# A change to a kernel

A Trainium2 kernel in raw Bass. Each change is traced through the code before it is run; then its result is given, and at the end why.

## The inputs

From the reference program:

~~~python
kernel_name = 'mk_macaron_d2_jaxref_r4_c2dba2'
~~~

The reference program's inputs, by name, type and shape:

~~~text
L0_attn_x: float32 [2, 2048, 256]
L0_attn_Wq: float32 [256, 256]
L0_attn_Wk: float32 [256, 256]
L0_attn_Wv: float32 [256, 256]
L0_attn_Wo: float32 [256, 256]
L0_attn_Wa: float32 [256, 16]
L0_attn_ba: float32 [16]
L0_attn_Wb: float32 [256, 16]
L0_attn_bb: float32 [16]
L0_attn_Wgd: float32 [256, 128]
L0_attn_Wgu: float32 [128, 256]
L0_attn_rms_w: float32 [16, 16]
L0_attn_qcw: float32 [256, 4]
L0_attn_qcb: float32 [256]
L0_attn_kcw: float32 [256, 4]
L0_attn_kcb: float32 [256]
L0_attn_vcw: float32 [256, 4]
L0_attn_vcb: float32 [256]
L0_ffn_gate_w: float32 [8, 256]
L0_ffn_gate_b: float32 [8]
L0_ffn_expert_w: float32 [8, 256, 256]
L0_ffn_expert_b: float32 [8, 256]
L1_attn_Wq: float32 [256, 256]
L1_attn_bq: float32 [256]
L1_attn_Wk: float32 [256, 256]
L1_attn_bk: float32 [256]
L1_attn_Wv: float32 [256, 256]
L1_attn_bv: float32 [256]
L1_attn_Wo: float32 [256, 256]
L1_attn_bo: float32 [256]
L1_attn_Whel: float32 [16, 64, 16]
L1_attn_bhel: float32 [16, 64]
L1_ffn_prototypes: float32 [32, 256]
L1_ffn_B: float32 [32, 16, 256]
L1_ffn_A: float32 [32, 256, 16]
L1_ffn_bias: float32 [32, 256]
L1_ffn_temp: float32 []
~~~

## The kernel

This version passes the check below. Parts that the changes do not touch are left out, as marked.

~~~python
import math
from contextlib import ExitStack
import concourse.bass as bass
from concourse import mybir
F32 = mybir.dt.float32
F16 = mybir.dt.float16
BF16 = mybir.dt.bfloat16
U32 = mybir.dt.uint32
ALU = mybir.AluOpType
ACT = mybir.ActivationFunctionType
AX = mybir.AxisListType
P = 128
# ... lines 13 to 15 left out
D = 256
CT = D // P
BLK = 512
# ... lines 19 to 23 left out
class Scope:
# ... lines 25 to 28 left out
    def __exit__(self, *error):
# ... lines 30 to 32 left out
        return self.stack.__exit__(*error)
    def sb(self, name, shape, dtype=F32):
        return self.stack.enter_context(self.nc.sbuf_tensor(f"{self.stage}_{name}", shape, dtype))
    def ps(self, name, shape, dtype=F32):
        return self.stack.enter_context(self.nc.psum_tensor(f"{self.stage}_{name}", shape, dtype))
    def sem(self, name):
        self.semaphores.append(self.nc.alloc_semaphore(f"{self.stage}_{name}"))
        return self.semaphores[-1]
def tokens(i, size=BLK):
    return bass.ds(i * size, size)
def over_tiles(ap, tiles):
    return ap.unsqueeze(1).broadcast_to([ap.shape[0], tiles, ap.shape[1]])
# ... lines 45 to 59 left out
def layer_norm(nc, c, stage, xn, sums, parts=None, x_loaded=None):
    x, mean_matrix = c["x"], c["mean_matrix"]
    SLOTS = 4
    with Scope(nc, stage) as s:
        mean = s.ps("mean", [P, 2, BLK])
        var = s.ps("var", [P, 2, BLK])
# ... lines 66 to 72 left out
        with nc.Block() as block:
# ... lines 74 to 93 left out
            def _(act):
                nc.scalar.preload_act_table_set(LOG_EXP_SET)
                for n in range(NBLK + 4):
# ... lines 97 to 109 left out
                    if n >= 4 and parts is not None:
                        m = n - 4
                        act.wait_ge(normed, (m + 1) * CT)
                        nc.scalar.activation(parts[:, 0, :, tokens(m)], xn[:, :, tokens(m)], ACT.Copy).then_inc(high_ready, 1)
# ... lines 114 to 142 left out
def gated_experts(nc, c, dram, stage, x_loaded=None):
    E = dram["gate_w"].shape[2]
    x = c["x"]
    with Scope(nc, stage) as s:
# ... lines 147 to 165 left out
        logit_sum = s.ps("logit_sum", [P, B * E])
        pre = s.ps("pre", [P, 4, BLK])
# ... lines 168 to 175 left out
        with nc.Block() as block:
            @block.sync
            def _(sp):
                for tile, table in ((gate_w, "gate_w"), (gate_b, "gate_b")):
                    sp.dma_start(tile[:], dram[table]).then_inc(tables_loaded, 16)
# ... lines 181 to 187 left out
            def _(pe):
# ... lines 189 to 193 left out
                pe.sem_inc(pre_ready, CREDIT)
# ... lines 195 to 208 left out
            def _(act):
# ... lines 210 to 213 left out
                act.sem_inc(hidden_ready, CREDIT)
                def high_weights(pair, slot):
                    act.wait_ge(expert_loaded[slot], (pair + 1) * 16)
                    act.wait_ge(pre_ready, (pair * 2 + slot + 1) * PER_EXPERT)
                    nc.scalar.activation(weights[:, slot, 0].rearrange("p t d -> p (t d)"), expert[:, slot, 0:CT * D], ACT.Copy).then_inc(high_ready, 1)
# ... lines 219 to 239 left out
            def _(dve):
                dve.wait_ge(tables_loaded, 32)
                nc.vector.tensor_reduce(pooled[:], sums[:].rearrange("p c (b n) -> p c b n", b=B), AX.X, ALU.add).then_inc(gate_step, 1)
# ... lines 243 to 248 left out
                nc.vector.scalar_tensor_tensor(logits[:], logit_sum[:].rearrange("p (b e) -> p b e", b=B), float(D) / T,
                                               over_tiles(gate_b[:], B), ALU.mult, ALU.add).then_inc(gate_step, 1)
# ... lines 251 to 261 left out
                nc.vector.tensor_reduce(total[:], chosen[:], AX.X, ALU.add).then_inc(gate_step, 1)
# ... lines 263 to 268 left out
                dve.sem_inc(added, SLOTS)
                with dve.Fori(0, E // 2) as pair:
                    for u in range(2):
                        for n in range(NBLK):
                            for o in range(CT):
# ... lines 274 to 277 left out
                                nc.vector.scalar_tensor_tensor(x[:, o, tokens(n)], hidden[:, k % SLOTS],
                                                               gate[:, b, bass.ds(pair * 2 + u, 1)], x[:, o, tokens(n)],
                                                               ALU.mult, ALU.add).then_inc(added, 1)
def prototype_mixture(nc, c, dram, stage, result=None):
# ... lines 282 to 287 left out
    with Scope(nc, stage) as s:
# ... lines 289 to 321 left out
        d2 = s.ps("d2", [P, 2, BLK])
        turned = s.ps("turned", [P, 2, BLK])
        low_sum = s.ps("low_sum", [P, 2, BLK])
        out = s.ps("out", [P, 2, BLK])
# ... lines 326 to 337 left out
        with nc.Block() as block:
            @block.sync
            def _(sp):
                for tile, table in ((proto, "proto"), (proto_rows, "proto_rows"), (temp, "temp"), (numbers, "numbers"), (down, "proto_B"),
                                    (up, "proto_A"), (bias, "proto_bias"), (spread, "proto_spread")):
                    sp.dma_start(tile[:], dram[table]).then_inc(loaded, 16)
# ... lines 344 to 420 left out
            def _(pool):
                for i, (table, parts) in enumerate(TABLES):
                    pool.wait_ge(tables_high, i + 1)
                    nc.gpsimd.tensor_tensor(parts[:, 1], table[:], parts[:, 0], ALU.subtract).then_inc(tables_rest, 1)
# ... lines 425 to 429 left out
            def _(act):
# ... lines 431 to 439 left out
                for table, parts in TABLES:
                    nc.scalar.activation(parts[:, 0], table[:], ACT.Copy).then_inc(tables_high, 1)
                nc.scalar.activation(spread_exact[:], spread[:], ACT.Copy).then_inc(tables_high, 1)
                act.wait_ge(route_step, 2 + 2 * TILES)
                nc.scalar.activation(ratio[:], gap[:], ACT.Exp).then_inc(ratio_ready, 1)
                for n in range(NBLK):
                    act.wait_ge(mix_turned_ready, n + 1)
                    nc.scalar.activation(mix_parts[:, 0, tokens(n)], mix_turned[0:NP, n % 2], ACT.Copy).then_inc(mix_high_ready, 1)
                act.sem_inc(wide_ready, AHEAD)
                with act.Fori(0, NBLK // 2) as pair:
                    for k in range(2 * RT):
# ... lines 451 to 453 left out
                        nc.scalar.activation(wide[:, k % 2], wide_sum[:, k % 2], ACT.Copy).then_inc(wide_ready, 1)
                        act.wait_ge(low_ready, count + 1 + AHEAD)
                        act.wait_ge(used, count + 1)
                        nc.scalar.activation(low_parts[:, 0, k % 4], low[:, k % 2], ACT.Copy).then_inc(low_high_ready, 1)
            @block.vector
            def _(dve):
# ... lines 460 to 471 left out
                for n in range(NBLK):
                    dve.wait_ge(d2_ready, n + 1)
                    nc.vector.tensor_scalar(dist[:, tokens(n)], d2[0:NP, n % 2], p2[:, 0:1], 0.0, ALU.add, ALU.max).then_inc(clamped_ready, 1)
# ... lines 475 to 488 left out
                nc.vector.tensor_scalar(share[:, 1], ratio[:], 1.0, None, ALU.add).then_inc(route_step, 1)
# ... lines 490 to 495 left out
                for rank in range(2):
                    nc.vector.tensor_tensor(picked[:, rank], numbers[:].unsqueeze(1).broadcast_to([P, TILES, NP]),
                                            whichf[:, :, rank:rank + 1].broadcast_to([P, TILES, NP]), ALU.is_equal).then_inc(route_step, 1)
                dve.wait_ge(route_step, done + 7)
                for rank in range(2):
                    nc.vector.tensor_tensor(picked[:, rank], picked[:, rank],
                                            share[:, rank].unsqueeze(2).broadcast_to([P, TILES, NP]), ALU.mult).then_inc(route_step, 1)
                dve.wait_ge(route_step, done + 9)
                nc.vector.tensor_tensor(picked[:, 0], picked[:, 0], picked[:, 1], ALU.add).then_inc(picked_ready, 1)
# ... lines 505 to 508 left out
                dve.sem_inc(low_ready, AHEAD)
                dve.sem_inc(used, CREDIT)
                dve.sem_inc(added, CT)
                dve.sem_inc(low_rest_ready, AHEAD)
                with dve.Fori(0, NBLK // 2) as pair:
                    for k in range(2 * RT + 1):
# ... lines 515 to 519 left out
                        if k > 0 and k % RT == 0:
                            n = pair * 2 + k // RT - 1
                            dve.wait_ge(used, (n + 1) * RT + CREDIT)
                            for o in range(CT):
                                nc.vector.tensor_tensor(x[:, o, tokens(n)], x[:, o, tokens(n)], out[:, o], ALU.add).then_inc(added, 1)
HEADS = 16
HD = D // HEADS
# ... lines 527 to 533 left out
MAX_ROW = HX + 3 * HD
V_SCALE = 16.0
PROB_SCALE = 256.0
ONES = 2 * HD
V_COLS = ONES + 1
def project_qkv(nc, c, dram, stage, xn, qk, v):
    with Scope(nc, stage) as s:
# ... lines 541 to 547 left out
        acc = s.ps("acc", [P, 4, BLK])
# ... lines 549 to 557 left out
        with nc.Block() as block:
            @block.sync
            def _(sp):
                for tile, table in ((w_qk, "att_w_qk"), (w_v, "att_w_v"), (b_qk, "att_b_qk"), (b_v, "att_b_v")):
                    sp.dma_start(tile[:], dram[table]).then_inc(loaded, 16)
                for r in range(len(steps) // HALF):
                    w, tile, n = steps[r * HALF]
                    rows = w * BH * HD + (n // HALF) * D + tile * P
# ... lines 566 to 596 left out
            def _(dve):
# ... lines 598 to 608 left out
                for i in range(N // P):
                    k = len(steps) + i
                    dve.wait_ge(acc_ready, k + 1)
                    nc.vector.tensor_tensor(v_sum[:, i % 2], acc[:, k % 4, 0:D], b_v[:], ALU.add).then_inc(v_ready, 1)
# ... lines 613 to 615 left out
                    nc.vector.tensor_scalar(columns[:, :, 0:HD], by_head, V_SCALE, None, ALU.mult).then_inc(v_step, 1)
                    dve.wait_ge(v_step, 2 * i + 1)
                    nc.vector.scalar_tensor_tensor(columns[:, :, HD:ONES], by_head, V_SCALE, columns[:, :, 0:HD],
                                                   ALU.mult, ALU.subtract).then_inc(v_step, 1)
                nc.vector.memset(v[:, :, :, ONES], V_SCALE)
def helical_features(nc, c, dram, stage, qk):
# ... lines 622 to 625 left out
    STEPS = T // BLK
# ... lines 627 to 629 left out
    with Scope(nc, stage) as s:
# ... lines 631 to 643 left out
        acc = s.ps("acc", [P, ACC, 2, BLK])
        more_squares = s.ps("more_squares", [P, 2, BLK])
# ... lines 646 to 654 left out
        def choose(row):
            at = slice(row, row + COMBOS)
            return chosen[at], c["identity"][at, at].unsqueeze(2).broadcast_to([COMBOS, COMBOS, BLK])
        with nc.Block() as block:
# ... lines 659 to 689 left out
            def _(act):
# ... lines 691 to 707 left out
                nc.scalar.activation(*choose(PART_ROWS[1]), ACT.Copy).then_inc(chosen_ready, 1)
# ... lines 709 to 714 left out
            def _(dve):
                def split_bias():
# ... lines 717 to 722 left out
                    for number, row in enumerate(PART_ROWS):
                        at = slice(row, row + COMBOS)
                        left = turned[at]
                        for part in range(number):
# ... lines 727 to 738 left out
                def square_sum(k):
# ... lines 740 to 742 left out
                    nc.vector.tensor_tensor(norm_sq[:, k % 2], more_squares[:, k % 2], squares[:, k % 2], ALU.add).then_inc(norm_ready, 1)
# ... lines 744 to 770 left out
def head_attention(nc, c, dram, stage, v):
    with Scope(nc, stage) as s:
# ... lines 773 to 784 left out
        scores = s.ps("scores", [P, 2, T // 2])
        peek = s.ps("peek", [P, 2, BLK])
        out = s.ps("out", [P, 2, BLK])
# ... lines 788 to 795 left out
        STEPS = 2 * QT
# ... lines 797 to 806 left out
        W_CREDIT, H_CREDIT, R_CREDIT, K_CREDIT, O_CREDIT = 2 * STEPS, 4, 4, 2, 2
# ... lines 808 to 815 left out
        with nc.Block() as block:
            @block.sync
            def _(sp):
                hel, dot = dram["att_hel"], dram["att_dot"]
                def load(quad, slot):
                    head = quad * SLOTS + slot
                    at_q, at_k = bass.ds(head * PAIRS, PAIRS), bass.ds(head * PAIRS + BH * PAIRS, PAIRS)
                    for parity in range(2):
                        rows = slice(parity * PAIRS, (parity + 1) * PAIRS)
                        more_rows = slice(HX + parity * PAIRS, HX + (parity + 1) * PAIRS)
                        for tile, rows_of, number, source in (
# ... lines 827 to 829 left out
                            sp.dma_start(tile[rows_of, slot, number], source).then_inc(loaded[slot], 16)
                    for part, (q_part, k_part) in enumerate(((0, 0), (0, 1), (1, 0))):
                        rows = slice(HX + part * HD, HX + (part + 1) * HD)
                        sp.dma_start(q[rows, slot, 0], dot[q_part, bass.ds(head * HD, HD)]).then_inc(loaded[slot], 16)
                        sp.dma_start(k[rows, slot, 0], dot[k_part, bass.ds(head * HD + BH * HD, HD)]).then_inc(loaded[slot], 16)
# ... lines 835 to 838 left out
                def store_out(quad, slot, half):
                    head = quad * SLOTS + slot
                    sp.wait_ge(out_copied, head * 2 + half + 1 + O_CREDIT)
                    for j in (1, 0):
                        queries = tokens(half * 2 + j)
                        for part in range(2):
                            sp.dma_start(dram["att_o"][part, bass.ds(head * HD, HD), queries], out_copy[j * WIDE + part * HD:j * WIDE + (part + 1) * HD, half]
# ... lines 846 to 867 left out
            def _(pool):
                for slot in range(SLOTS):
                    nc.gpsimd.memset(v_head[:, slot, :, V_COLS:], 0.0)
                pool.sem_inc(rest_b_ready, R_CREDIT)
# ... lines 872 to 881 left out
            def _(pe):
# ... lines 883 to 895 left out
                def score(quad, slot, step):
# ... lines 897 to 901 left out
                    for number, rows in ((1, P), (0, MAX_ROW + 1)):
                        for j in range(2):
                            mm = nc.tensor.matmul(scores[:, step % 2, tokens(j)], k[0:rows, slot, number, tile * P:(tile + 1) * P],
                                                  q[0:rows, slot, number, tokens(half * 2 + j)], start=number == 1, stop=number == 0)
# ... lines 906 to 932 left out
                pe.sem_inc(weighed, W_CREDIT)
# ... lines 934 to 944 left out
            def _(act):
# ... lines 946 to 953 left out
                def copy_out(head, half):
                    act.wait_ge(weighed, head * STEPS + (half + 1) * QT + W_CREDIT)
                    act.wait_ge(out_stored[half], head * 96 + 1)
                    nc.scalar.activation(out_copy[:, half], out[:, half], ACT.Copy).then_inc(out_copied, 1)
# ... lines 958 to 963 left out
                act.sem_inc(high_ready, H_CREDIT)
                act.sem_inc(out_copied, O_CREDIT)
# ... lines 966 to 971 left out
            def _(dve):
                def read_peeks(quad, slot, numbers):
                    head = quad * SLOTS + slot
                    for m in numbers:
# ... lines 976 to 978 left out
                        nc.vector.tensor_reduce(maxima[:, m:m + 1], peek[:, m % 2], AX.X, ALU.max).then_inc(peek_read, 1)
                def shifts(quad, slot):
                    head = quad * SLOTS + slot
                    dve.wait_ge(peek_read, (head + 1) * PEEKS + K_CREDIT)
                    nc.vector.tensor_reduce(tile_max[:], maxima[:].rearrange("p (t b) -> p t b", b=4), AX.X, ALU.max).then_inc(max_step, 1)
                def shift_rows(quad, slot, first=False):
# ... lines 985 to 989 left out
                    nc.vector.tensor_scalar(shift_row[:], out[0:QT, 0, 0:P], -LOGIT_SCALE, math.log(PROB_SCALE), ALU.mult, ALU.add
# ... lines 991 to 1010 left out
                dve.sem_inc(peek_read, K_CREDIT)
                dve.sem_inc(max_step, 1)
                dve.sem_inc(rest_a_ready, R_CREDIT)
                for half in range(2):
                    dve.sem_inc(out_stored[half], 1)
# ... lines 1016 to 1025 left out
def project_out(nc, c, dram, stage):
    x = c["x"]
    ROWS = P // BH
    with Scope(nc, stage) as s:
# ... lines 1030 to 1034 left out
        acc = s.ps("acc", [P, 2, CT, BLK])
# ... lines 1036 to 1038 left out
        with nc.Block() as block:
            @block.sync
            def _(sp):
# ... lines 1042 to 1045 left out
                for b in range(B):
                    for tile in range(CT):
                        first = b * HEADS + tile * HEADS // CT
                        sp.dma_start(inv[:, tile, b * T:(b + 1) * T],
                                     dram["att_inv"][first:first + HEADS // CT].unsqueeze(1).broadcast_to([HEADS // CT, HD, T])).then_inc(inv_loaded[b], 16)
# ... lines 1051 to 1072 left out
            def _(dve):
                def add(n):
                    for o in range(CT):
                        dve.wait_ge(acc_ready, n * CT + o + 1)
                        nc.vector.scalar_tensor_tensor(x[:, o, tokens(n)], acc[:, n % 2, o], b_o[:, o:o + 1], x[:, o, tokens(n)],
                                                       ALU.add, ALU.add).then_inc(added, 1)
# ... lines 1079 to 1081 left out
                for n in range(NBLK):
# ... lines 1083 to 1085 left out
                    nc.vector.tensor_tensor(parts[:, 0, :, tokens(n)], parts[:, 0, :, tokens(n)], parts[:, 1, :, tokens(n)], ALU.add).then_inc(whole, 1)
# ... lines 1087 to 1090 left out
                    if n >= 1:
                        add(n - 1)
                add(NBLK - 1)
def helical_attention(nc, c, dram, stage):
    dram["att_dot"] = nc.dram_tensor("att_dot", (2, 2 * BH * HD, T), F16, kind="Internal").ap()
    dram["att_hel"] = nc.dram_tensor("att_hel", (2, 2, 2 * BH * PAIRS, T), F16, kind="Internal").ap()
    dram["att_o"] = nc.dram_tensor("att_o", (2, BH * HD, T), F32, kind="Internal").ap()
# ... lines 1098 to 1113 left out
QUARTERS = 4
JQ = 16 // QUARTERS
SPAN = 64
CHUNK = 8
CHUNKS = SPAN // CHUNK
SOLVE, MIX = 0, CHUNK * CHUNK
K_IN = MIX + CHUNK * CHUNK
K_OUT = K_IN + CHUNK * HD
Q_IN = K_OUT + CHUNK * HD
DECAY = Q_IN + CHUNK * HD
RECORD = DECAY + 1
def delta_gates(nc, c, dram, stage, xn):
    with Scope(nc, stage) as s:
# ... lines 1127 to 1133 left out
        acc = s.ps("acc", [P, 2, BLK])
        acc_down = s.ps("acc_down", [P, 2, BLK])
        acc_up = s.ps("acc_up", [P, 2, CT, BLK])
        loaded, ab_sum, ab_ready, ab_clipped = s.sem("loaded"), s.sem("ab_sum"), s.sem("ab_ready"), s.sem("ab_clipped")
        down_sum, down_ready, up_sum, gate_ready, stored = s.sem("down_sum"), s.sem("down_ready"), s.sem("up_sum"), s.sem("gate_ready"), s.sem("stored")
        with nc.Block() as block:
            @block.sync
            def _(sp):
                for tile, table in ((w_ab, "delta_w_ab"), (b_ab, "delta_b_ab"), (w_down, "delta_w_down"), (w_up, "delta_w_up")):
                    sp.dma_start(tile[:], dram[table]).then_inc(loaded, 16)
# ... lines 1144 to 1193 left out
def delta_projections(nc, c, dram, stage, xn, qkv):
    with Scope(nc, stage) as s:
# ... lines 1196 to 1198 left out
        acc = s.ps("acc", [P, 4, BLK])
# ... lines 1200 to 1204 left out
        with nc.Block() as block:
# ... lines 1206 to 1222 left out
            def _(act):
# ... lines 1224 to 1230 left out
                for r in range(len(rounds)):
                    if r >= 2:
                        act.wait_ge(tap_done, (r - 1) * PER_ROUND)
                    for n in range(NBLK):
                        act.wait_ge(acc_ready, r * NBLK + n + 1)
                        at = TAPS - 1 + n % HALF * BLK
                        nc.scalar.activation(pre[:, r % 2, n // HALF, at:at + BLK], acc[:, (r * NBLK + n) % 4], ACT.Copy).then_inc(pre_ready, 1)
                        if n % HALF == HALF - 1:
# ... lines 1239 to 1241 left out
                            nc.scalar.activation(qkv[:, w, tile, b * T:(b + 1) * T], pre[:, r % 2, b, 0:T], ACT.Copy,
# ... lines 1243 to 1247 left out
            def _(dve):
                nc.vector.memset(pre[:, :, :, 0:TAPS - 1], 0.0).then_inc(zeroed, 1)
                for r, (w, tile) in enumerate(rounds):
                    for tap in range(1, TAPS):
                        for b in range(B):
# ... lines 1253 to 1257 left out
                            nc.vector.scalar_tensor_tensor(part, pre[:, r % 2, b, tap:tap + T], taps[:, w, tile, tap:tap + 1], part,
                                                           ALU.mult, ALU.add).then_inc(tap_done, 1)
def delta_normalise(nc, c, dram, stage, qkv):
    with Scope(nc, stage) as s:
# ... lines 1262 to 1264 left out
        sums = s.ps("sums", [P, 2, BLK])
# ... lines 1266 to 1316 left out
def delta_chunks(nc, c, dram, stage, number):
    PARTS = P // BH
    RUNS = T // SPAN // PARTS // 2
    N_CHUNKS = RUNS * CHUNKS
    C = CHUNK
    with Scope(nc, stage) as s:
        kq = s.sb("kq", [P, 2, RUNS, HD, SPAN])
# ... lines 1324 to 1327 left out
        terms = s.sb("terms", [P, 4, CHUNKS, C, HD])
        own_terms = s.sb("own_terms", [P, 2, CHUNKS, C, HD])
        solve_terms = s.sb("solve_terms", [P, N_CHUNKS, C - 1, C - 1])
        record = s.sb("record", [P, 2, CHUNKS, RECORD])
# ... lines 1332 to 1345 left out
        def multiply_row(engine, out, run, w, t):
            return engine.tensor_tensor(out[:, :, 0:t + w], by_token(0, run)[:, :, 0:t + w],
                                        by_token(w, run)[:, :, t].unsqueeze(2).broadcast_to([P, CHUNKS, t + w, HD]), ALU.mult)
        with nc.Block() as block:
            @block.sync
            def _(sp):
                for b in range(B):
                    for part in range(PARTS):
                        at = slice((b * PARTS + part) * HEADS, (b * PARTS + part + 1) * HEADS)
                        first = (part * 2 + number) * RUNS
                        for w, name in enumerate(("delta_k", "delta_q")):
                            sp.dma_start(kq[at, w].rearrange("p r i t -> p r (i t)"),
                                         dram[name][b, first:first + RUNS].rearrange("r (h i) t -> h r (i t)", i=HD)).then_inc(loaded, 16)
                            sp.dma_start(ab[at, w], dram["delta_ab"][b, w * HEADS:(w + 1) * HEADS, first * SPAN:(first + RUNS) * SPAN]).then_inc(loaded, 16)
                for run in range(RUNS):
# ... lines 1361 to 1363 left out
                    for b in range(B):
                        for part in range(PARTS):
                            at = slice((b * PARTS + part) * HEADS, (b * PARTS + part + 1) * HEADS)
                            sp.dma_start(dram["delta_record"][b, (part * 2 + number) * RUNS + run], record[at, run % 2].rearrange("p m e -> p (m e)")
                                         ).then_inc(stored[run % 2], 16)
                for slot in range(2):
                    sp.wait_ge(stored[slot], RUNS // 2 * B * PARTS * 16)
            @block.gpsimd
            def _(pool):
                pool.wait_ge(loaded, LOADED)
                for k, (run, w, t) in enumerate(pool_rows):
                    if k >= SLOTS:
                        pool.wait_ge(terms_read, k - SLOTS + 1)
                    multiply_row(nc.gpsimd, terms[:, k % SLOTS], run, w, t).then_inc(terms_ready, 1)
                pool.wait_ge(g_step, C + 1)
                for run in range(RUNS):
                    at = slice(run * CHUNKS, (run + 1) * CHUNKS)
                    if run >= 2:
                        pool.wait_ge(stored[run % 2], run // 2 * B * PARTS * 16)
                    for w, first, place in ((0, 0, K_IN), (1, 1, Q_IN)):
                        nc.gpsimd.tensor_tensor(record[:, run % 2, :, place:place + C * HD].rearrange("p m (t i) -> p m t i", i=HD), by_token(w, run),
                                                g[:, at, first:first + C, 0].unsqueeze(3).broadcast_to([P, CHUNKS, C, HD]), ALU.mult
                                                ).then_inc(pool_done, 1)
            @block.scalar
            def _(act):
                act.wait_ge(solve_step, SOLVED)
                for run in range(RUNS):
                    at = slice(run * CHUNKS, (run + 1) * CHUNKS)
                    if run >= 2:
                        act.wait_ge(stored[run % 2], run // 2 * B * PARTS * 16)
                    nc.scalar.activation(record[:, run % 2, :, SOLVE:SOLVE + C * C], solve[:, at].rearrange("p n t s -> p n (t s)"), ACT.Copy).then_inc(copied, 1)
                    nc.scalar.activation(record[:, run % 2, :, DECAY], g[:, at, C, 0], ACT.Copy).then_inc(copied, 1)
            @block.vector
            def _(dve):
                nc.vector.memset(g[:], 1.0).then_inc(g_step, 1)
                nc.vector.memset(gram[:], 0.0).then_inc(zeroed, 1)
                nc.vector.memset(solve[:], 0.0).then_inc(zeroed, 1)
                dve.wait_ge(loaded, LOADED)
                for t in range(C):
                    dve.wait_ge(g_step, t + 1)
                    nc.vector.tensor_tensor(g[:, :, t + 1, 0:t + 1], g[:, :, t, 0:t + 1], alpha[:, :, t].unsqueeze(2).broadcast_to([P, N_CHUNKS, t + 1]),
                                            ALU.mult).then_inc(g_step, 1)
                dve.wait_ge(zeroed, 2)
                def sum_row(out, run, w, t):
                    return nc.vector.tensor_reduce(gram[:, w, run * CHUNKS:(run + 1) * CHUNKS, t, 0:t + w], out[:, :, 0:t + w], AX.X, ALU.add)
                own = 0
                for k, row in enumerate(pool_rows):
                    dve.wait_ge(terms_ready, k + 1)
                    sum_row(terms[:, k % SLOTS], *row).then_inc(terms_read, 1)
                    if own < len(own_rows) and own * len(pool_rows) <= k * len(own_rows):
                        if own >= 2:
                            dve.wait_ge(own_read, own - 1)
                        multiply_row(nc.vector, own_terms[:, own % 2], *own_rows[own]).then_inc(own_ready, 1)
                        if own >= 1:
                            dve.wait_ge(own_ready, own)
                            sum_row(own_terms[:, (own - 1) % 2], *own_rows[own - 1]).then_inc(own_read, 1)
                        own += 1
                dve.wait_ge(own_ready, len(own_rows))
                sum_row(own_terms[:, (own - 1) % 2], *own_rows[-1]).then_inc(own_read, 1)
                dve.wait_ge(terms_read, len(pool_rows))
                dve.wait_ge(own_read, len(own_rows))
                dve.wait_ge(g_step, C + 1)
                low = gram[:, 0, :, 1:, 0:C - 1]
                nc.vector.tensor_tensor(low, low, g[:, :, 1:C, 1:C], ALU.mult).then_inc(solve_step, 1)
                nc.vector.tensor_scalar(solve[:].rearrange("p n t s -> p n (t s)")[:, :, 0:C * C:C + 1], beta, -1.0, None, ALU.mult).then_inc(solve_step, 1)
                dve.wait_ge(solve_step, 2)
                nc.vector.tensor_tensor(low, low, beta[:, :, 1:].unsqueeze(3).broadcast_to([P, N_CHUNKS, C - 1, C - 1]), ALU.mult).then_inc(solve_step, 1)
                for t in range(1, C):
                    dve.wait_ge(solve_step, 3 + 2 * (t - 1))
                    nc.vector.tensor_tensor(solve_terms[:, :, 0:t, 0:t], solve[:, :, 0:t, 0:t].rearrange("p n s c -> p n c s"),
                                            gram[:, 0, :, t, 0:t].unsqueeze(2).broadcast_to([P, N_CHUNKS, t, t]), ALU.mult).then_inc(solve_step, 1)
                    dve.wait_ge(solve_step, 3 + 2 * (t - 1) + 1)
                    nc.vector.tensor_reduce(solve[:, :, t, 0:t], solve_terms[:, :, 0:t, 0:t], AX.X, ALU.add, negate=True).then_inc(solve_step, 1)
                for run in range(RUNS):
                    at = slice(run * CHUNKS, (run + 1) * CHUNKS)
                    if run >= 2:
                        dve.wait_ge(stored[run % 2], run // 2 * B * PARTS * 16)
                    nc.vector.tensor_tensor(record[:, run % 2, :, MIX:MIX + C * C].rearrange("p m (t s) -> p m t s", s=C), gram[:, 1, at],
                                            g[:, at, 1:, 1:], ALU.mult).then_inc(dve_done, 1)
                    nc.vector.tensor_tensor(record[:, run % 2, :, K_OUT:K_OUT + C * HD].rearrange("p m (i s) -> p m i s", s=C),
                                            kq[:, 0, run].rearrange("p i (m u) -> p m i u", u=C),
                                            g[:, at, C, 1:].unsqueeze(2).broadcast_to([P, CHUNKS, HD, C]), ALU.mult).then_inc(dve_done, 1)
def delta_recurrence(nc, c, dram, stage):
    C = CHUNK
    LANES = 2
    JL = JQ // LANES
# ... lines 1450 to 1460 stand in the diff
        o_halves = s.sb("o_halves", [P, 2, JQ, C, FOLD])
        o_quarters = s.sb("o_quarters", [P, 2, JQ, C, FOLD // 2])
        o_out = s.sb("o_out", [P, 2, JQ, SPAN])
        loaded = [s.sem(f"loaded{slot}") for slot in range(2)]
# ... lines 1465 to 1470 stand in the diff
        STEP = 6
        BEFORE = STEP * CHUNKS * 2
        C0 = BEFORE + 1
        O_CREDIT = 2 * CHUNKS
        def wait_chains(queue, count):
            for lane in range(LANES):
                queue.wait_ge(chain[lane], count)
        with nc.Block() as block:
            @block.sync
            def _(sp):
                def load(pair, slot):
                    for b in range(B):
                        half = slice(b * P // B, (b + 1) * P // B)
                        chunk = bass.ds(pair * 2 + slot, 1)
                        sp.dma_start(record[half, slot].rearrange("p m e -> p (m e)"), dram["delta_record"][b, chunk].squeeze(0).unsqueeze(1)
                                     .broadcast_to([HEADS, QUARTERS, CHUNKS * RECORD])).then_inc(loaded[slot], 16)
                        sp.dma_start(vt[half, slot], dram["delta_v"][b, chunk].rearrange("r (p j) t -> (r p) (j t)", j=JQ)).then_inc(loaded[slot], 16)
                def store(pair, slot):
                    sp.wait_ge(o_ready, (pair * 2 + slot + 1) * CHUNKS + O_CREDIT)
                    for b in range(B):
                        half = slice(b * P // B, (b + 1) * P // B)
                        sp.dma_start(dram["delta_o"][b, bass.ds(pair * 2 + slot, 1)].rearrange("r (p j) t -> (r p) (j t)", j=JQ),
                                     o_out[half, slot]).then_inc(stored[slot], 16)
                for slot in range(2):
                    load(0, slot)
                with sp.Fori(1, ROUNDS // 2) as pair:
                    for slot in range(2):
                        store(pair - 1, slot)
                        load(pair, slot)
                for slot in range(2):
                    store(ROUNDS // 2 - 1, slot)
                for slot in range(2):
                    sp.wait_ge(stored[slot], ROUNDS // 2 * 32 + 32)
            @block.scalar
            def _(act):
                with act.Fori(0, ROUNDS // 2) as pair:
                    for slot in range(2):
                        act.wait_ge(loaded[slot], (pair + 1) * LOADS)
                        wait_chains(act, (pair * 2 + slot) * CHUNKS * STEP + 1)
                        for j in range(JQ):
# ... lines 1511 to 1536 stand in the diff
                            pool.wait_ge(o_ready, number + O_CREDIT - 1)
                            nc.gpsimd.tensor_tensor(o_quarters[:, m % 2], o_halves[:, m % 2, :, :, 0:FOLD // 2], o_halves[:, m % 2, :, :, FOLD // 2:],
                                                    ALU.add).then_inc(o_quarters_ready, 1)
            @block.vector
            def _(dve):
                def outputs(pair, slot, m):
                    dve.wait_ge(o_quarters_ready, (pair * 2 + slot) * CHUNKS + m + 1)
                    if m == 0:
                        dve.wait_ge(stored[slot], pair * 32 + 32)
                    nc.vector.tensor_reduce(o_out[:, slot, :, m * C:(m + 1) * C], o_quarters[:, m % 2], AX.X, ALU.add).then_inc(o_ready, 1)
                def product(out, matrix, vector, rows, columns):
                    return nc.vector.tensor_tensor(out, matrix.rearrange("p (r c) -> p r c", c=columns).unsqueeze(1).broadcast_to([P, JL, rows, columns]),
                                                   vector.unsqueeze(2).broadcast_to([P, JL, rows, columns]), ALU.mult)
                def link(slot, m, number, at):
                    table = record[:, slot, m]
                    for lane in range(LANES):
                        js = slice(lane * JL, (lane + 1) * JL)
                        dve.wait_ge(chain[lane], number * STEP + C0 + at)
                        if at == 0:
                            ins = product(terms[:, slot, m, js, :, 0:HD], table[:, K_IN:K_IN + C * HD], state[:, (m - 1) % 4, js], C, HD)
                        elif at == 1:
                            ins = nc.vector.tensor_reduce(error[:, m % 2, js], terms[:, slot, m, js], AX.X, ALU.add)
# ... lines 1559 to 1567 stand in the diff
                for lane in range(LANES):
                    dve.sem_inc(chain[lane], BEFORE)
                    dve.wait_ge(chain[lane], BEFORE)
                    nc.vector.memset(state[:, 3, lane * JL:(lane + 1) * JL], 0.0).then_inc(chain[lane], 1)
                dve.sem_inc(o_ready, O_CREDIT)
                for slot in range(2):
                    dve.sem_inc(stored[slot], 32)
                with dve.Fori(0, ROUNDS // 2) as pair:
                    for slot in range(2):
                        dve.wait_ge(v_ready, pair * 2 + slot + 1)
                        for m in range(CHUNKS):
                            number = (pair * 2 + slot) * CHUNKS + m
                            for at in range(STEP):
                                if at == 5:
                                    if m >= 1:
                                        outputs(pair, slot, m - 1)
                                    dve.wait_ge(decayed, number + 1)
                                link(slot, m, number, at)
                        outputs(pair, slot, CHUNKS - 1)
def delta_output(nc, c, dram, stage):
    x = c["x"]
    with Scope(nc, stage) as s:
        o_all = s.sb("o_all", [P, CT, N])
        gate = s.sb("gate", [P, CT, N])
        w_o = s.sb("w_o", [P, CT, D])
        rms_w = s.sb("rms_w", [P, CT])
        eps = s.sb("eps", [P, 1])
        squares = s.sb("squares", [P, 2, CT, BLK])
        log_sq = s.sb("log_sq", [P, 2, CT, BLK])
        inv = s.sb("inv", [P, 2, CT, BLK])
        sums = s.ps("sums", [P, 2, CT, BLK])
        acc = s.ps("acc", [P, 2, CT, BLK])
        tables_loaded, loaded = s.sem("tables_loaded"), [s.sem(f"loaded{b}") for b in range(B)]
        eps_ready, squares_ready, sums_ready, log_ready, inv_ready, step_done, acc_ready, added = (
            s.sem("eps_ready"), s.sem("squares_ready"), s.sem("sums_ready"), s.sem("log_ready"), s.sem("inv_ready"),
            s.sem("step_done"), s.sem("acc_ready"), s.sem("added"))
        with nc.Block() as block:
            @block.sync
            def _(sp):
                for tile, table in ((w_o, "delta_w_o"), (rms_w, "delta_rms_w")):
                    sp.dma_start(tile[:], dram[table]).then_inc(tables_loaded, 16)
                for b in range(B):
                    for tile in range(CT):
                        sp.dma_start(o_all[:, tile, b * T:(b + 1) * T].rearrange("p (r t) -> p r t", t=SPAN),
                                     dram["delta_o"][b, :, tile * P:(tile + 1) * P].rearrange("r p t -> p r t")).then_inc(loaded[b], 16)
                    sp.dma_start(gate[:, :, b * T:(b + 1) * T], dram["delta_gate"][:, :, b * T:(b + 1) * T]).then_inc(loaded[b], 16)
            @block.tensor
            def _(pe):
                pe.wait_ge(tables_loaded, 32)
                for n in range(NBLK + 1):
                    if n < NBLK:
                        pe.wait_ge(squares_ready, n + 1)
                        if n >= 2:
                            pe.wait_ge(log_ready, n - 1)
                        for tile in range(CT):
                            mm = nc.tensor.matmul(sums[:, n % 2, tile], c["head_sum"][:], squares[:, n % 2, tile], start=True, stop=True)
                        mm.then_inc(sums_ready, 1)
                    if n >= 1:
                        pe.wait_ge(step_done, n * 2 * CT)
                        if n >= 3:
                            pe.wait_ge(added, n - 2)
                        for o in range(CT):
                            for tile in range(CT):
                                mm = nc.tensor.matmul(acc[:, (n - 1) % 2, o], w_o[:, tile, o * P:(o + 1) * P], o_all[:, tile, tokens(n - 1)],
                                                      start=tile == 0, stop=tile == CT - 1)
                        mm.then_inc(acc_ready, 1)
            @block.scalar
            def _(act):
                def lengths(n):
                    act.wait_ge(sums_ready, n + 1)
                    nc.scalar.activation(log_sq[:, n % 2], sums[:, n % 2], ACT.Ln, bias=eps[:, 0:1], scale=1.0 / 16).then_inc(log_ready, 1)
                    act.wait_ge(log_ready, n + 1)
                    if n >= 2:
                        act.wait_ge(step_done, (n - 1) * 2 * CT)
                    nc.scalar.activation(inv[:, n % 2], log_sq[:, n % 2], ACT.Exp, scale=-0.5).then_inc(inv_ready, 1)
                nc.scalar.preload_act_table_set(LOG_EXP_SET)
                act.wait_ge(eps_ready, 1)
                for n in range(NBLK):
                    if n % (NBLK // B) == 0:
                        act.wait_ge(loaded[n // (NBLK // B)], 16 * (CT + 1))
# ... lines 1648 to 1654 left out
            def _(dve):
                nc.vector.memset(eps[:], RMS_EPS).then_inc(eps_ready, 1)
                dve.wait_ge(tables_loaded, 32)
                for n in range(NBLK + 1):
# ... lines 1659 to 1668 left out
                    if n >= 1:
                        dve.wait_ge(acc_ready, n)
                        nc.vector.tensor_tensor(x[:, :, tokens(n - 1)], x[:, :, tokens(n - 1)], acc[:, (n - 1) % 2], ALU.add).then_inc(added, 1)
def delta_attention(nc, c, dram, stage):
# ... lines 1673 to 1675 left out
    dram["delta_record"] = nc.dram_tensor("delta_record", (B, T // SPAN, HEADS, CHUNKS * RECORD), F32, kind="Internal").ap()
# ... lines 1677 to 1705 left out
def lay_out(inputs):
# ... lines 1707 to 1709 left out
    def helical_weights(w):
        out = np.zeros((8, HD, CT, 2, 2, QG, PAIRS), np.float32)
        for head in range(HEADS):
            tile, of_eight = divmod(head, 8)
            half, of_four = divmod(of_eight, QG)
            out[of_eight, :, tile, half, :, of_four] = w[head].reshape(PAIRS, 2, HD).transpose(2, 1, 0)
# ... lines 1716 to 1767 left out
~~~

## The check

Each version is built for the chip and then run in the instruction-level simulator with its race detector on. The run must end, and the outputs must be finite and agree with the reference within bounds. A version can fail by a data race, a semaphore race, a deadlock, NaN or inf, wrong values, a read of memory that it has not written, or a refusal by the build. The simulator fills memory that was never written with NaN and refuses most reads of bytes that still belong to an earlier tile. The race detector takes semaphore waits and drains, with what follows from them, as order. Queue order serves between TensorE's matmuls and transposes, except in the row-tile case below; on another engine it does not order a compute instruction's write after an earlier compute instruction's read, whatever the distance. It also counts as data races, when nothing orders them, two engines on one PSUM bank and 32-partition quadrant, reads included; two matmuls from different row tiles of one tiling mode into one bank and quadrant; and two Pool instructions in which different Q7 cores both read or both write the same 16 partitions, the cores being counted from each operand's start partition. A wait on an engine's compute instruction covers its earlier compute instructions. Most reads of SBUF or PSUM bytes last written under another tensor's name are refused, padding included.

## Change 1, to the kernel above

~~~diff
--- before.py
+++ after.py
@@ -1450,11 +1450,14 @@
     with Scope(nc, stage) as s:
         record = s.sb("record", [P, 2, CHUNKS, RECORD])
         vt = s.sb("vt", [P, 2, JQ, SPAN])
-        state = s.sb("state", [P, 4, JQ, HD])
+        banks = s.ps("banks", [P, 7, BLK])
+        state = banks[:, 0:4, 0:JQ * HD].rearrange("p n (j i) -> p n j i", j=JQ)
+        state_copy = s.sb("state_copy", [P, 4, JQ, HD])
         terms = s.sb("terms", [P, 2, CHUNKS, JQ, C, HD + 1])
-        error = s.sb("error", [P, 2, JQ, C])
+        error = banks[:, 4, 0:2 * JQ * C].rearrange("p (n j c) -> p n j c", n=2, j=JQ)
         u_terms = s.sb("u_terms", [P, 2, JQ, C, C])
-        u = s.sb("u", [P, 4, JQ, C])
+        u = banks[:, 5:7, 0:JQ * C].rearrange("p n (j c) -> p n j c", j=JQ)
+        u_copy = s.sb("u_copy", [P, 4, JQ, C])
         s_terms = s.sb("s_terms", [P, 2, JQ, HD, C + 1])
         o_terms = s.sb("o_terms", [P, 2, JQ, C, HD + C])
         FOLD = (HD + C) // 2
@@ -1465,6 +1468,7 @@
         stored = [s.sem(f"stored{slot}") for slot in range(2)]
         o_halves_ready, o_quarters_ready = s.sem("o_halves_ready"), s.sem("o_quarters_ready")
         chain = [s.sem(f"chain{lane}") for lane in range(LANES)]
+        state_copied, u_copied = s.sem("state_copied"), s.sem("u_copied")
         v_ready, decayed, o_terms_ready, o_ready = s.sem("v_ready"), s.sem("decayed"), s.sem("o_terms_ready"), s.sem("o_ready")
         ROUNDS = T // SPAN
         LOADS = 3 * B * 16 - B * 16
@@ -1511,26 +1515,32 @@
                             ins = nc.scalar.activation(terms[:, slot, :, j, :, HD], vt[:, slot, j].rearrange("p (m t) -> p m t", t=C), ACT.Copy)
                         ins.then_inc(v_ready, 1)
                         for m in range(CHUNKS):
-                            wait_chains(act, ((pair * 2 + slot) * CHUNKS + m) * STEP + C0)
+                            wait_chains(act, ((pair * 2 + slot) * CHUNKS + m) * STEP + C0 + 1)
                             nc.scalar.activation(s_terms[:, m % 2, :, :, C], state[:, (m - 1) % 4], ACT.Copy,
                                                  scale=record[:, slot, m, DECAY:DECAY + 1]).then_inc(decayed, 1)
+                            number = (pair * 2 + slot) * CHUNKS + m
+                            act.wait_ge(o_terms_ready, number * 2 + O_CREDIT - 6)
+                            nc.scalar.activation(state_copy[:, (m - 1) % 4], state[:, (m - 1) % 4], ACT.Copy).then_inc(state_copied, 1)
+                            wait_chains(act, number * STEP + C0 + 5)
+                            nc.scalar.activation(u_copy[:, m % 4], u[:, m % 2], ACT.Copy).then_inc(u_copied, 1)
             @block.gpsimd
             def _(pool):
+                pool.sem_inc(o_terms_ready, O_CREDIT)
                 with pool.Fori(0, ROUNDS // 2) as pair:
                     for slot in range(2):
                         pool.wait_ge(loaded[slot], (pair + 1) * LOADS)
                         for m in range(CHUNKS):
                             number = (pair * 2 + slot) * CHUNKS + m
                             table = record[:, slot, m]
-                            wait_chains(pool, number * STEP + C0)
-                            nc.gpsimd.tensor_tensor(o_terms[:, m % 2, :, :, 0:HD], state[:, (m - 1) % 4].unsqueeze(2).broadcast_to([P, JQ, C, HD]),
+                            pool.wait_ge(state_copied, number + 1)
+                            nc.gpsimd.tensor_tensor(o_terms[:, m % 2, :, :, 0:HD], state_copy[:, (m - 1) % 4].unsqueeze(2).broadcast_to([P, JQ, C, HD]),
                                                     table[:, Q_IN:Q_IN + C * HD].rearrange("p (t i) -> p t i", i=HD).unsqueeze(1)
                                                     .broadcast_to([P, JQ, C, HD]), ALU.mult).then_inc(o_terms_ready, 1)
-                            wait_chains(pool, number * STEP + C0 + 4)
-                            nc.gpsimd.tensor_tensor(o_terms[:, m % 2, :, :, HD:], u[:, m % 4].unsqueeze(2).broadcast_to([P, JQ, C, C]),
+                            pool.wait_ge(u_copied, number + 1)
+                            nc.gpsimd.tensor_tensor(o_terms[:, m % 2, :, :, HD:], u_copy[:, m % 4].unsqueeze(2).broadcast_to([P, JQ, C, C]),
                                                     table[:, MIX:MIX + C * C].rearrange("p (t s) -> p t s", s=C).unsqueeze(1)
                                                     .broadcast_to([P, JQ, C, C]), ALU.mult).then_inc(o_terms_ready, 1)
-                            pool.wait_ge(o_terms_ready, number * 2 + 2)
+                            pool.wait_ge(o_terms_ready, number * 2 + 2 + O_CREDIT)
                             nc.gpsimd.tensor_tensor(o_halves[:, m % 2], o_terms[:, m % 2, :, :, 0:FOLD], o_terms[:, m % 2, :, :, FOLD:], ALU.add
                                                     ).then_inc(o_halves_ready, 1)
                             pool.wait_ge(o_halves_ready, number + 1)
@@ -1559,9 +1569,9 @@
                         elif at == 2:
                             ins = product(u_terms[:, m % 2, js], table[:, SOLVE:SOLVE + C * C], error[:, m % 2, js], C, C)
                         elif at == 3:
-                            ins = nc.vector.tensor_reduce(u[:, m % 4, js], u_terms[:, m % 2, js], AX.X, ALU.add)
+                            ins = nc.vector.tensor_reduce(u[:, m % 2, js], u_terms[:, m % 2, js], AX.X, ALU.add)
                         elif at == 4:
-                            ins = product(s_terms[:, m % 2, js, :, 0:C], table[:, K_OUT:K_OUT + C * HD], u[:, m % 4, js], HD, C)
+                            ins = product(s_terms[:, m % 2, js, :, 0:C], table[:, K_OUT:K_OUT + C * HD], u[:, m % 2, js], HD, C)
                         else:
                             ins = nc.vector.tensor_reduce(state[:, m % 4, js], s_terms[:, m % 2, js], AX.X, ALU.add)
                         ins.then_inc(chain[lane], 1)
~~~

### Trace

**Step 1. The hunks.**
- H1: `banks` is a PSUM tensor [128, 7, 512] F32. `state` becomes a view of banks 0 to 3, `error` of bank 4 and `u` of banks 5 and 6 (two slots instead of four). New SBUF tensors are `state_copy` and `u_copy`, four slots each.
- H2: new semaphores `state_copied` and `u_copied`.
- H3, ScalarE: the decay waits for C0 + 1 instead of C0. A wait on `o_terms_ready`, a copy of state, a chain wait for C0 + 5 and a copy of u are added.
- H3, Pool: `o_terms_ready` gets a credit of 16. Both chain waits give way to `state_copied` and `u_copied`, the operands become the copies, and the own wait rises by O_CREDIT.
- H4: DVE steps 3 and 4 use `u[:, m % 2]`.

**Step 2. Shapes and space.** JQ = 4, HD = 256/16 = 16, C = 8, LANES = 2, JL = 2.
- `state` takes columns 0:64 of a 512-column bank and splits into (4, 16). `error` takes 2·4·8 = 64 columns. `u` takes 32 columns of each of two banks.
- PSUM use is 7 of 8 banks. The hunks and the printed kernel together show all the allocation lines of this scope up to the semaphores, and none adds another PSUM tensor. `delta_gates` fills 2 + 2 + 4 = 8 banks in its own scope, so nothing persistent appears to hold a bank.
- In SBUF, `state_copy` replaces `state` at 1024 bytes and `u_copy` replaces `u` at 512, while `error` leaves. Use shrinks.

**Step 3. Operand legality.** Does any DVE instruction take two PSUM tensors? The Trainium skill's PSUM page says that a second one would read as zeros.
- Step 0: SBUF `table` and PSUM `state`, out to SBUF.
- Step 2: `table` and `error`. Step 4: `table` and `u`.
- Steps 1, 3 and 5 reduce SBUF into PSUM as F32, a 4-byte write, which is allowed. The memset of slot 3 is F32 too.
- ScalarE reads PSUM and writes SBUF. Pool now reads only `state_copy`, `u_copy` and `record`, all SBUF. No engine gets a forbidden operand, and each instruction touches one bank.

**Step 4. Chain values.** BEFORE = 6·8·2 = 96 and C0 = 97. Each lane gets 96 by `sem_inc` and 1 by memset, so it stands at 97 before step 0 of number 0. Step `at` of number n leaves 97 + 6n + at + 1. Hence C0 + 1 means both lanes finished step 0, and C0 + 5 means both finished step 4. For n = 0 these are 98 and 102, for n = 10 they are 158 and 162, and both are reached.

**Step 5. State banks, DVE against ScalarE.** Reads of one bank by two engines count as conflicts too.
- n = 0: DVE step 0 reads bank 3. The decay and `state_copy` read bank 3 after chain ≥ 98 on both lanes, so they follow both DVE reads.
- DVE step 5 of n = 0 writes bank 0 and step 0 of n = 1 reads bank 0. ScalarE may still be copying bank 3: a different bank.
- The next DVE access to bank 3 is step 5 of n = 3. It follows `dve.wait_ge(decayed, number + 1)` = 4. Decay(3) comes after state_copy(0) on ScalarE, and a wait on it covers the earlier copy.
- Middle trip n = 10 (slot 1, m = 2): ScalarE reads bank 1 after 158, and DVE writes bank 1 at n = 13 after decayed ≥ 14, well past state_copy(10).
- Slot wrap: m = 7 writes bank 3 and the next m = 0 reads (−1)%4 = 3. The order holds there too, and the last number needs nothing more.

**Step 6. u banks, now two slots.** Can DVE step 3 of n = 2 write bank 5 while u_copy(0) reads it?
- u_copy(0) runs after chain ≥ 102 on both lanes, hence after both step 4 reads.
- DVE step 5 of n = 1 waited for decayed ≥ 2. Decay(1) follows u_copy(0) in ScalarE's stream. Step 3 of n = 2 is behind that wait, so bank 5 is free.
- Steps 3 and 4 of n = 1 use bank 6 while u_copy(0) may read bank 5: distinct.
- Bank 4 is touched by DVE only, each lane in its own columns, behind its own chain wait.

**Step 7. The SBUF copies.** RAW: Pool waits `state_copied ≥ n+1` and `u_copied ≥ n+1`, each incremented once per number by the copy itself. WAR: ScalarE at n waits `o_terms_ready ≥ 2n + 16 − 6`.
- n = 0 to 3: 10, 12, 14, 16, all met by the credit of 16, with fresh slots.
- n = 4: 18, the credit plus both products of number 0. state_copy(4) reuses slot 3, read by the first product of 0; u_copy(4) reuses slot 0, read by the second. Both are over.
- n = 15: 40 = 16 + 24, products of 0 to 11. This matches reuse distance 4.
- The write after write of the copies runs through Pool's read and is ordered likewise.

**Step 8. Semaphore order.** All increments of `o_terms_ready` come from Pool: the credit first, then one per product. The value 18 needs the credit and two products, and no other engine can supply it. Pool's own wait 2n + 2 + 16 is exactly both products of n. The new semaphores have ScalarE as sole writer.

**Step 9. What the removed Pool chain waits carried.** They also ordered `o_halves(n)` (slot n%2) after quarters(n−2), which reads that slot.
- Now Pool waits u_copied ≥ n+1. u_copy(n) waited for step 4 of n, behind DVE's outputs(n−2) and its `o_quarters_ready ≥ n−1`, which is quarters(n−2). The order survives.
- `o_terms(n)` against halves(n−2): `pool.wait_ge(o_halves_ready, number + 1)` at n−2 stands in Pool's stream.
- `record` reuse: SP's store waits for the slot's last output, which follows the Pool products and decays. The load follows.
- `s_terms` column C is written two numbers later, after chain C0 + 1, past step 5 of n−2.

**Step 10. Deadlock.** ScalarE at n needs Pool's products of n−4. Those need copies of n−4 and, through quarters(n−5), outputs up to n−7. DVE step 5 of n needs decay(n) and quarters(n−1). Quarters(n−1) need u_copy(n−1), which needs step 4 of n−1. Every edge points to an earlier step. At a slot boundary ScalarE's `v` copies wait behind u_copy of m = 7, which needs only step 4. No cycle appears.

**Step 11. First writes.** Bank 3 is memset in both lanes, all 64 columns, before number 0. The others are written in whole by both lanes before ScalarE reads them, all under the name `banks`. Values stay F32, so the arithmetic is the same.

**Step 12. Weighing.** No fault was found. The riskiest new access is ScalarE's read of `u[:, m % 2]` against DVE's step 3 two numbers later. `dve.wait_ge(decayed, number + 1)` closes it, with decay(n+1) behind u_copy(n) on ScalarE. The version is expected to pass.

Verdict before the run: it passes the check (chance of passing: 90 in 100).

### Result

The version passed the check. It also gave the right result on a Trainium2 chip.

## Why change 1 passed

A near version failed with a data race:

~~~text
PsumBankConflict: PSUM bank conflict (core 0): DVE READ(delta_scan_state) and the earlier Activation READ(delta_scan_state) both use PSUM bank 0, partitions 0-31, and nothing orders them: the earlier instruction is Activation instruction #416 and engine DVE is only synchronized with Activation instructions through #414.
Prior Instruction I-3644 : ACT Activation wait:S[delta_scan_o_terms_ready]>=R[Activation_tmp_3641] out=[dt.float32@delta_scan_state_copy_set+192:[[256, 128], [1, 64]]] in=[dt.float32@delta_scan_state_set+192:[[256, 128], [1, 64]], 0, 1, 0] func=ActivationFunctionType.Copy  update:S[delta_scan_state_copied]++1
[cut]
~~~

From that version to this one:

~~~diff
--- before.py
+++ after.py
@@ -1451,10 +1451,11 @@
         record = s.sb("record", [P, 2, CHUNKS, RECORD])
         vt = s.sb("vt", [P, 2, JQ, SPAN])
-        state = s.ps("state", [P, 4, JQ, HD])
+        banks = s.ps("banks", [P, 7, BLK])
+        state = banks[:, 0:4, 0:JQ * HD].rearrange("p n (j i) -> p n j i", j=JQ)
         state_copy = s.sb("state_copy", [P, 4, JQ, HD])
         terms = s.sb("terms", [P, 2, CHUNKS, JQ, C, HD + 1])
-        error = s.ps("error", [P, 2, JQ, C])
+        error = banks[:, 4, 0:2 * JQ * C].rearrange("p (n j c) -> p n j c", n=2, j=JQ)
         u_terms = s.sb("u_terms", [P, 2, JQ, C, C])
-        u = s.ps("u", [P, 4, JQ, C])
+        u = banks[:, 5:7, 0:JQ * C].rearrange("p n (j c) -> p n j c", j=JQ)
         u_copy = s.sb("u_copy", [P, 4, JQ, C])
         s_terms = s.sb("s_terms", [P, 2, JQ, HD, C + 1])
@@ -1515,5 +1516,5 @@
                         ins.then_inc(v_ready, 1)
                         for m in range(CHUNKS):
-                            wait_chains(act, ((pair * 2 + slot) * CHUNKS + m) * STEP + C0)
+                            wait_chains(act, ((pair * 2 + slot) * CHUNKS + m) * STEP + C0 + 1)
                             nc.scalar.activation(s_terms[:, m % 2, :, :, C], state[:, (m - 1) % 4], ACT.Copy,
                                                  scale=record[:, slot, m, DECAY:DECAY + 1]).then_inc(decayed, 1)
@@ -1521,6 +1522,6 @@
                             act.wait_ge(o_terms_ready, number * 2 + O_CREDIT - 6)
                             nc.scalar.activation(state_copy[:, (m - 1) % 4], state[:, (m - 1) % 4], ACT.Copy).then_inc(state_copied, 1)
-                            wait_chains(act, number * STEP + C0 + 4)
-                            nc.scalar.activation(u_copy[:, m % 4], u[:, m % 4], ACT.Copy).then_inc(u_copied, 1)
+                            wait_chains(act, number * STEP + C0 + 5)
+                            nc.scalar.activation(u_copy[:, m % 4], u[:, m % 2], ACT.Copy).then_inc(u_copied, 1)
             @block.gpsimd
             def _(pool):
@@ -1569,7 +1570,7 @@
                             ins = product(u_terms[:, m % 2, js], table[:, SOLVE:SOLVE + C * C], error[:, m % 2, js], C, C)
                         elif at == 3:
-                            ins = nc.vector.tensor_reduce(u[:, m % 4, js], u_terms[:, m % 2, js], AX.X, ALU.add)
+                            ins = nc.vector.tensor_reduce(u[:, m % 2, js], u_terms[:, m % 2, js], AX.X, ALU.add)
                         elif at == 4:
-                            ins = product(s_terms[:, m % 2, js, :, 0:C], table[:, K_OUT:K_OUT + C * HD], u[:, m % 4, js], HD, C)
+                            ins = product(s_terms[:, m % 2, js, :, 0:C], table[:, K_OUT:K_OUT + C * HD], u[:, m % 2, js], HD, C)
                         else:
                             ins = nc.vector.tensor_reduce(state[:, m % 4, js], s_terms[:, m % 2, js], AX.X, ALU.add)
~~~

The easiest break is DVE and ScalarE meeting in a PSUM bank, where two reads also conflict. `state = banks[:, 0:4, 0:JQ * HD]` gives each slot its own bank. DVE step 0 of the next number therefore reads another bank than the one `state_copy` is reading. The wait for `C0 + 1` puts the decay after both lanes' step 0 on the shared slot, and `C0 + 5` puts the u copy after both lanes' step 4. Reuse is closed by `dve.wait_ge(decayed, number + 1)`: the next decay follows the earlier u copy on ScalarE.

In the near version `[P, 4, JQ, HD]` is 4·64·4 = 1024 bytes, inside one 2048-byte bank. I-3644 is the copy at offset 192, slot 3. The message puts a DVE read of `state` on bank 0 with it, unordered. The DVE instruction is not printed. Away from a slot boundary, step 0 of a next number would conflict too, since no DVE wait before that step covers the state copy of the number before; but by then DVE's wait on `decayed` covers the decay right before the copy, #415, and the message says #414, so the reported read is step 0 of the same number, as `C0` did not follow it. The slot-per-bank layout answers the first case, the `+ 1` the second. Neither edit was run alone.

The rule of bank and 32-partition quadrant, reads included, comes from the message and the Trainium skill's PSUM page.

The trace in hindsight. Step 5 decided it, with step 6 for the u banks. One clause of step 3 is false: Pool does not read only `state_copy`, `u_copy` and `record`, since it also reads `o_terms` and `o_halves`. Both are SBUF tensors, so the step's conclusion stands. The recount agrees: 96 + 1 = 97; 98 and 102 for number 0; 158 and 162 for number 10; 18 at number 4 and 40 at number 15 for `o_terms_ready`. The passing run settles for the checker the doubts on PSUM room, on a persistent bank and on deadlock; the chip's right result is separate evidence that seven banks fit and the operands work there. Step 12 named the u read as the riskiest access, while the near run broke on the state read, which step 5 had already closed.

To carry over. When small rotating buffers move from SBUF to PSUM and a second engine reads them, count which slots share a 2 KiB bank, and order or separate every pair of accesses by bank and quadrant, reads against reads included.
